# A hand-synchronised Bass kernel for a gated cross-attention and feed-forward block, with split-precision matmuls, pipelined over pairs of batch items

A Trainium2 kernel in raw Bass, reviewed for correctness before it was run.

## The reference

~~~python
import numpy as np
import jax
import jax.numpy as jnp
def _softmax(x, axis=-1):
    return jax.nn.softmax(x, axis=axis)
def _gelu(x):
    return jax.nn.gelu(x, approximate=True)
def _silu(x):
    return jax.nn.silu(x)
def _sigmoid(x):
    return jax.nn.sigmoid(x)
def _layernorm(x, axis=-1, eps=1e-05):
    m = jnp.mean(x, axis=axis, keepdims=True)
    v = jnp.var(x, axis=axis, keepdims=True)
    return (x - m) / jnp.sqrt(v + eps)
def _scatter_add(tgt, idx, src, axis=0):
    return tgt.at[idx].add(src)
def _segment_sum(src, seg, n):
    return jax.ops.segment_sum(src, seg, n)
kernel_name = 'mk_flamingo_gated_d1_seqx_r8_08dbc1'
def setup_inputs(seed: int=0):
    np.random.seed(seed)
    _w = jnp.asarray
    def _rec_inputs():
        import jax
        import jax.numpy as jnp
        _rk = jax.random.key(seed)
        x = 0.0001212 + 1 * jax.random.normal(jax.random.fold_in(_rk, 1), (8, 128, 512), jnp.float32)
        _lenS = 128 - jax.random.randint(jax.random.fold_in(_rk, 7), (8,), 0, max(1, 128 // 4) + 1, jnp.int32)
        _lenS2 = 128 - jax.random.randint(jax.random.fold_in(_rk, 8), (8,), 0, max(1, 128 // 4) + 1, jnp.int32)
        _ctx_4096P = jax.random.normal(jax.random.fold_in(_rk, 11), (8, 16, 512), jnp.float32)
        _ctx_4096c = jax.random.dirichlet(jax.random.fold_in(_rk, 511), 0.3 * jnp.ones((16,), jnp.float32), (8, 128))
        _ctx_4096t = jnp.einsum('bsk,bkd->bsd', _ctx_4096c, _ctx_4096P)
        _ctx_4096t = _ctx_4096t * jax.lax.rsqrt(jnp.mean(jnp.square(_ctx_4096t)) + 1e-12) * 0.953939
        ctx_4096 = -0.000125008 + 0.999885 * (_ctx_4096t + 0.3 * jax.random.normal(jax.random.fold_in(_rk, 611), (8, 128, 512), jnp.float32))
        _g = jax.random.normal(jax.random.fold_in(_rk, 9001), (2, 1), jnp.float32)
        _g = jnp.sign(_g) * jnp.maximum(jnp.abs(_g), 1.0) + (_g == 0) * 1.0
        g_xattn = _g[0]
        g_ffn = _g[1]
        return (x, ctx_4096, g_xattn, g_ffn)
    x, ctx_4096, g_xattn, g_ffn = _rec_inputs()
    def _L0_xattn_setup():
        import jax, jax.numpy as jnp
        import numpy as np
        N, C, S = (16, 64, 512)
        rng = jax.random.key(seed)
        k1, k2, k3 = jax.random.split(rng, 3)
        return {'key': jax.random.normal(k1, (N, C, S), dtype=jnp.float32), 'value': jax.random.normal(k2, (N, C, S), dtype=jnp.float32), 'query': jax.random.normal(k3, (N, C, S), dtype=jnp.float32)}
    _L0_xattn_all = _L0_xattn_setup()
    _L0_xattn_in = {k: v for k, v in _L0_xattn_all.items() if k in ()}
    del _L0_xattn_all
    def _L0_ffn_setup():
        import jax, jax.numpy as jnp
        import numpy as np
        HID, INT, LAT, NE, K = (512, 1024, 256, 8, 2)
        LN_EPS = 1e-05
        def _layernorm(x, gamma, beta):
            mu = jnp.mean(x, axis=-1, keepdims=True)
            var = jnp.var(x, axis=-1, keepdims=True)
            return (x - mu) * jax.lax.rsqrt(var + LN_EPS) * gamma + beta
        key = jax.random.key(seed)
        ks = jax.random.split(key, 8)
        s = lambda d: 1.0 / np.sqrt(d)
        return {'hidden_states': jax.random.normal(ks[0], (4, 256, HID), jnp.float32), 'gate_w': jax.random.normal(ks[1], (HID, NE), jnp.float32) * s(HID), 'up_w': jax.random.normal(ks[2], (HID, INT), jnp.float32) * s(HID), 'down_w': jax.random.normal(ks[3], (INT, HID), jnp.float32) * s(INT), 'fc1_w': jax.random.normal(ks[4], (HID, LAT), jnp.float32) * s(HID), 'fc2_w': jax.random.normal(ks[5], (LAT, HID), jnp.float32) * s(LAT), 'expert_w': jax.random.normal(ks[6], (LAT, LAT), jnp.float32), 'ln_gamma': jnp.ones((HID,), jnp.float32), 'ln_beta': jnp.zeros((HID,), jnp.float32)}
    _L0_ffn_all = _L0_ffn_setup()
    _L0_ffn_in = {k: v for k, v in _L0_ffn_all.items() if k in ('gate_w', 'up_w', 'down_w', 'fc1_w', 'fc2_w', 'expert_w', 'ln_gamma', 'ln_beta')}
    del _L0_ffn_all
    return {'x': x, 'ctx_4096': ctx_4096, 'g_xattn': g_xattn, 'g_ffn': g_ffn, 'L0_ffn_gate_w': _L0_ffn_in['gate_w'], 'L0_ffn_up_w': _L0_ffn_in['up_w'], 'L0_ffn_down_w': _L0_ffn_in['down_w'], 'L0_ffn_fc1_w': _L0_ffn_in['fc1_w'], 'L0_ffn_fc2_w': _L0_ffn_in['fc2_w'], 'L0_ffn_expert_w': _L0_ffn_in['expert_w'], 'L0_ffn_ln_gamma': _L0_ffn_in['ln_gamma'], 'L0_ffn_ln_beta': _L0_ffn_in['ln_beta']}
def reference(x, ctx_4096, g_xattn, g_ffn, L0_ffn_gate_w, L0_ffn_up_w, L0_ffn_down_w, L0_ffn_fc1_w, L0_ffn_fc2_w, L0_ffn_expert_w, L0_ffn_ln_gamma, L0_ffn_ln_beta):
    import jax
    import jax.numpy as jnp
    def _L0_xattn_ref(key, value, query):
        import jax, jax.numpy as jnp
        import numpy as np
        N, C, S = (16, 64, 512)
        KC = key.shape[1]
        sim = jnp.einsum('ncs,nds->ncd', key, query) * KC ** (-0.5)
        sim = jax.nn.softmax(sim, axis=1)
        context = jnp.einsum('ncd,nds->ncs', sim, value)
        return context
    def _L0_ffn_ref(hidden_states, gate_w, up_w, down_w, fc1_w, fc2_w, expert_w, ln_gamma, ln_beta):
        import jax, jax.numpy as jnp
        import numpy as np
        HID, INT, LAT, NE, K = (512, 1024, 256, 8, 2)
        LN_EPS = 1e-05
        def _layernorm(x, gamma, beta):
            mu = jnp.mean(x, axis=-1, keepdims=True)
            var = jnp.var(x, axis=-1, keepdims=True)
            return (x - mu) * jax.lax.rsqrt(var + LN_EPS) * gamma + beta
        logits = jnp.einsum('bsh,he->bse', hidden_states, gate_w)
        routing_weights, selected_experts = jax.lax.top_k(logits, K)
        h = jax.nn.relu(jnp.einsum('bsh,hi->bsi', hidden_states, up_w)) ** 2
        shared_out = jnp.einsum('bsi,ih->bsh', h, down_w)
        x_latent = jnp.einsum('bsh,hl->bsl', hidden_states, fc1_w)
        expert_out = jnp.einsum('bsl,lm->bsm', x_latent, expert_w)
        moe_out = expert_out * jnp.sum(routing_weights, axis=-1, keepdims=True)
        routed_out = jnp.einsum('bsl,lh->bsh', moe_out, fc2_w)
        return _layernorm(shared_out + routed_out, ln_gamma, ln_beta)
    x = x + jnp.tanh(g_xattn[0]) * _L0_xattn_ref(ctx_4096, ctx_4096, _layernorm(x, axis=-1))
    x = x + jnp.tanh(g_ffn[0]) * _L0_ffn_ref(_layernorm(x, axis=-1), L0_ffn_gate_w, L0_ffn_up_w, L0_ffn_down_w, L0_ffn_fc1_w, L0_ffn_fc2_w, L0_ffn_expert_w, L0_ffn_ln_gamma, L0_ffn_ln_beta)
    return x
_drawn_inputs = setup_inputs
def setup_inputs(seed=0):
    import zlib
    import numpy as np
    out = dict(_drawn_inputs(seed))
    spreads = {'L0_ffn_ln_gamma': (1.0, 0.2), 'L0_ffn_ln_beta': (0.0, 0.1)}
    factors = {}
    for name, (base, spread) in spreads.items():
        noise = np.random.default_rng([zlib.crc32(name.encode()), seed]).standard_normal(out[name].shape)
        drawn = base * np.exp(spread * noise) if base else spread * noise
        out[name] = jnp.asarray(drawn.astype(out[name].dtype))
    for name, factor in factors.items():
        out[name] = (out[name] * factor).astype(out[name].dtype)
    return out
~~~

## The kernel

A first version; none has passed the check yet.

The kernel computes the whole block on one core. Attention of pair `n = g + 1` is interleaved with the feed-forward part of pair `g`, so that every engine has work while another waits. Each matmul operand is split into a rounded F32R part and an F32R remainder, and three products recover close to fp32 accuracy. The routed path is folded once into `W = fc1 @ expert @ fc2`, and the tanh gates are folded into the attention probabilities, gamma and beta. Ordering between engines is by explicit semaphores, and many of the wait values follow `nth(n, b)`.

~~~python
from contextlib import ExitStack
import concourse.bass as bass
from concourse import mybir
F32 = mybir.dt.float32
F32R = mybir.dt.float32r
ALU = mybir.AluOpType
ACT = mybir.ActivationFunctionType
AX = mybir.AxisListType
P = 128
PAIR = 2
EPS = 1e-5
RING = 4
def flamingo_block(nc, x, ctx_in, g_xattn, g_ffn, gate_w, up_w, down_w, fc1_w, fc2_w, expert_w,
                   ln_gamma, ln_beta, out):
    BATCH, TOK, HID = x.shape
    INNER = up_w.shape[1]
    LAT = fc1_w.shape[1]
    NE = gate_w.shape[1]
    KH = HID // P
    KI = INNER // P
    KL = LAT // P
    GROUPS = BATCH // PAIR
    GT = PAIR * TOK
    UPS = KI // PAIR
    SCALE = float(TOK) ** -0.5
    assert TOK == P and HID == 512 and GT * PAIR == 512 and NE == 8
    def nth(n, b):
        return PAIR * n + b + 1
    def is_first(g):
        return isinstance(g, int) and g == 0
    stack = ExitStack()
    with stack:
        def sb(name, shape, dt=F32):
            return stack.enter_context(nc.sbuf_tensor(name, shape, dt))
        def bank(name):
            return stack.enter_context(nc.psum_tensor(name, [P, 512], F32))
        def sem(name):
            return stack.enter_context(nc.semaphore(name))
        up_bank = [bank("up_bank0"), bank("up_bank1")]
        down_bank = [bank("down_bank0"), bank("down_bank1")]
        routed_bank = bank("routed_bank")
        ctx_bank = bank("ctx_bank")
        tok_bank = bank("tok_bank")
        small_bank = bank("small_bank")
        xs = sb("xs", [P, BATCH, HID])
        ctx = sb("ctx", [P, PAIR, HID])
        v_hi = sb("v_hi", [P, PAIR, HID], F32R)
        v_lo = sb("v_lo", [P, PAIR, HID], F32R)
        ctxT_hi = sb("ctxT_hi", [P, PAIR, KH, TOK], F32R)
        ctxT_lo = sb("ctxT_lo", [P, PAIR, KH, TOK], F32R)
        qT_hi = sb("qT_hi", [P, PAIR, KH, TOK], F32R)
        qT_lo = sb("qT_lo", [P, PAIR, KH, TOK], F32R)
        normed = sb("normed", [P, PAIR, HID])
        hT_hi = sb("hT_hi", [P, KH, GT], F32R)
        hT_lo = sb("hT_lo", [P, KH, GT], F32R)
        act2 = sb("act2", [P, 2, PAIR, GT])
        act2_hi = sb("act2_hi", [P, KI, GT], F32R)
        act2_lo = sb("act2_lo", [P, KI, GT], F32R)
        y = sb("y", [P, PAIR, HID])
        probs = sb("probs", [P, PAIR, TOK])
        probs_hi = sb("probs_hi", [P, PAIR, TOK], F32R)
        probs_lo = sb("probs_lo", [P, PAIR, TOK], F32R)
        raw = sb("raw", [P, RING, 1024])
        up_hi = sb("up_hi", [P, UPS, KH, PAIR * P], F32R)
        up_lo = sb("up_lo", [P, UPS, KH, PAIR * P], F32R)
        down_hi = sb("down_hi", [P, KI, HID], F32R)
        down_lo = sb("down_lo", [P, KI, HID], F32R)
        W_hi = sb("W_hi", [P, KH, HID], F32R)
        W_lo = sb("W_lo", [P, KH, HID], F32R)
        lat_hi = sb("lat_hi", [P, KL, HID], F32R)
        lat_lo = sb("lat_lo", [P, KL, HID], F32R)
        expert_hi = sb("expert_hi", [P, KL, LAT], F32R)
        expert_lo = sb("expert_lo", [P, KL, LAT], F32R)
        fc2_hi = sb("fc2_hi", [P, KL, HID], F32R)
        fc2_lo = sb("fc2_lo", [P, KL, HID], F32R)
        gate = sb("gate", [P, KH, NE])
        gate_hl = sb("gate_hl", [P, KH, 2, NE], F32R)
        gamma = sb("gamma", [P, HID])
        beta = sb("beta", [P, HID])
        gates = sb("gates", [P, 2])
        ident = sb("ident", [P, P])
        neg_half = sb("neg_half", [P, 1])
        LNS = ("x", "x1", "y")
        stats = {k: sb(f"stats_{k}", [P, PAIR, 6]) for k in LNS}
        moments = {k: sb(f"moments_{k}", [P, PAIR, 2]) for k in LNS}
        rstd = {k: sb(f"rstd_{k}", [P, PAIR, 1]) for k in LNS}
        neg_max = sb("neg_max", [P, PAIR, 1])
        exp_sum = sb("exp_sum", [P, PAIR, 1])
        exp_inv = sb("exp_inv", [P, PAIR, 1])
        row_max = sb("row_max", [P, PAIR, 1])
        logits = sb("logits", [P, PAIR, NE])
        top8 = sb("top8", [P, PAIR, 8])
        route = sb("route", [P, PAIR])
        x_loaded = [sem(f"x_loaded{b}") for b in range(PAIR)]
        ctx_loaded = [sem(f"ctx_loaded{b}") for b in range(PAIR)]
        gates_loaded = sem("gates_loaded")
        gate_loaded = sem("gate_loaded")
        affine_loaded = sem("affine_loaded")
        PIECES = ["fc1", "expert", "fc2"] + [f"up{j}" for j in range(UPS)] + [f"down{j}" for j in range(UPS)]
        raw_loaded = {k: sem(f"{k}_loaded") for k in PIECES}
        out_stored = sem("out_stored")
        ident_zeroed = sem("ident_zeroed")
        ident_ready = sem("ident_ready")
        half_ready = sem("half_ready")
        tanh_ready = sem("tanh_ready")
        affine_ready = sem("affine_ready")
        hi_ready = {k: sem(f"{k}_hi_ready") for k in PIECES[1:]}
        lo_ready = {k: sem(f"{k}_lo_ready") for k in PIECES[1:]}
        gate_hi_ready = sem("gate_hi_ready")
        gate_lo_ready = sem("gate_lo_ready")
        fc1T_made = sem("fc1T_made")
        fc1T_hi_ready = sem("fc1T_hi_ready")
        fc1T_lo_ready = sem("fc1T_lo_ready")
        latW_made = sem("latW_made")
        latW_hi_ready = sem("latW_hi_ready")
        latW_lo_ready = sem("latW_lo_ready")
        W_made = sem("W_made")
        W_hi_ready = sem("W_hi_ready")
        W_lo_ready = sem("W_lo_ready")
        stats_ready = {k: sem(f"stats_{k}_ready") for k in LNS}
        moments_ready = {k: sem(f"moments_{k}_ready") for k in LNS}
        var_ready = {k: sem(f"var_{k}_ready") for k in LNS}
        rstd_ready = {k: sem(f"rstd_{k}_ready") for k in LNS}
        q_ready = sem("q_ready")
        v_hi_ready = sem("v_hi_ready")
        v_lo_ready = sem("v_lo_ready")
        ctxT_made = sem("ctxT_made")
        ctxT_hi_ready = sem("ctxT_hi_ready")
        ctxT_lo_ready = sem("ctxT_lo_ready")
        qT_made = sem("qT_made")
        qT_hi_ready = sem("qT_hi_ready")
        qT_lo_ready = sem("qT_lo_ready")
        scores_made = sem("scores_made")
        row_max_ready = sem("row_max_ready")
        neg_max_ready = sem("neg_max_ready")
        exp_ready = sem("exp_ready")
        exp_inv_ready = sem("exp_inv_ready")
        probs_ready = sem("probs_ready")
        probs_hi_ready = sem("probs_hi_ready")
        probs_lo_ready = sem("probs_lo_ready")
        attended = sem("attended")
        x1_ready = sem("x1_ready")
        h_ready = sem("h_ready")
        hT_made = sem("hT_made")
        hT_hi_ready = sem("hT_hi_ready")
        hT_lo_ready = sem("hT_lo_ready")
        up_made = sem("up_made")
        relu_ready = sem("relu_ready")
        square_ready = sem("square_ready")
        act2_hi_ready = sem("act2_hi_ready")
        act2_lo_ready = sem("act2_lo_ready")
        logits_made = sem("logits_made")
        logits_ready = sem("logits_ready")
        top_ready = sem("top_ready")
        route_ready = sem("route_ready")
        routed_made = sem("routed_made")
        scaled_ready = sem("scaled_ready")
        down_made = sem("down_made")
        y_ready = sem("y_ready")
        x1_beta_ready = sem("x1_beta_ready")
        y_gamma_ready = sem("y_gamma_ready")
        out_ready = sem("out_ready")
        def flat(t, *at):
            v = t[(slice(None),) + at]
            return v.rearrange("p a b -> p (a b)") if len(v.shape) == 3 else v
        piece = {
            "fc1": (fc1_w.rearrange("(k p) l -> p k l", p=P), raw[:, 0, 0:KH * LAT], None, None),
            "expert": (expert_w.rearrange("(k p) l -> p k l", p=P), raw[:, 1, 0:KL * LAT],
                       flat(expert_hi), flat(expert_lo)),
            "fc2": (fc2_w.rearrange("(k p) n -> p k n", p=P), raw[:, 2, 0:KL * HID],
                    flat(fc2_hi), flat(fc2_lo)),
        }
        for j in range(UPS):
            piece[f"up{j}"] = (up_w.rearrange("(k p) i -> p k i", p=P)[:, :, j * PAIR * P:(j + 1) * PAIR * P],
                               raw[:, (3 + j) % RING, 0:KH * PAIR * P], flat(up_hi, j), flat(up_lo, j))
            piece[f"down{j}"] = (down_w.rearrange("(k p) n -> p k n", p=P)[:, PAIR * j:PAIR * (j + 1), :],
                                 raw[:, (3 + UPS + j) % RING, 0:PAIR * HID],
                                 flat(down_hi, slice(PAIR * j, PAIR * (j + 1))),
                                 flat(down_lo, slice(PAIR * j, PAIR * (j + 1))))
        def f32(ap):
            return ap.bitcast(F32)
        def tokens(b):
            return slice(b * TOK, (b + 1) * TOK)
        block = stack.enter_context(nc.Block())
        @block.sync
        def _(sp):
            def load_x(n, b):
                if not is_first(n):
                    sp.wait_ge(stats_ready["x"], nth(n, b) - PAIR)
                sp.dma_start(xs[:, PAIR * n + b, :], x[PAIR * n + b]).then_inc(x_loaded[b], 16)
            def load_ctx(n, b):
                if not is_first(n):
                    sp.wait_ge(v_hi_ready, nth(n, b) - PAIR)
                    sp.wait_ge(v_lo_ready, nth(n, b) - PAIR)
                    sp.wait_ge(ctxT_made, nth(n, b) - PAIR)
                sp.dma_start(ctx[:, b, :], ctx_in[PAIR * n + b]).then_inc(ctx_loaded[b], 16)
            def load_piece(k):
                at = PIECES.index(k)
                if at >= RING:
                    before = PIECES[at - RING]
                    if before == "fc1":
                        sp.wait_ge(fc1T_made, KL)
                    else:
                        sp.wait_ge(hi_ready[before], 1)
                        sp.wait_ge(lo_ready[before], 1)
                src, dst, _, _ = piece[k]
                sp.dma_start(dst.rearrange("p (k n) -> p k n", k=src.shape[1]), src).then_inc(raw_loaded[k], 16)
            def store(g, b):
                sp.wait_ge(out_ready, nth(g, b))
                sp.dma_start(out[PAIR * g + b], xs[:, PAIR * g + b, :]).then_inc(out_stored, 16)
            load_x(0, 0)
            load_ctx(0, 0)
            load_x(0, 1)
            load_ctx(0, 1)
            for g_at, g_in in enumerate((g_xattn, g_ffn)):
                sp.dma_start(gates[:, g_at:g_at + 1], g_in.rearrange("(a d) -> a d", a=1).to_broadcast([P, 1])
                             ).then_inc(gates_loaded, 16)
            for k in PIECES[:5]:
                load_piece(k)
            sp.dma_start(gate[:], gate_w.rearrange("(k p) e -> p k e", p=P)).then_inc(gate_loaded, 16)
            for k in PIECES[5:7]:
                load_piece(k)
            load_x(1, 0)
            load_ctx(1, 0)
            load_x(1, 1)
            load_ctx(1, 1)
            for k in PIECES[7:]:
                load_piece(k)
            for t, src in ((gamma, ln_gamma), (beta, ln_beta)):
                sp.dma_start(t[:], src.rearrange("(a d) -> a d", a=1).to_broadcast([P, HID])
                             ).then_inc(affine_loaded, 16)
            with sp.Fori(0, GROUPS - 2) as g:
                for b in range(PAIR):
                    sp.wait_ge(stats_ready["x"], PAIR * g + b + 1 + PAIR)
                    sp.dma_start(xs[:, PAIR * g + 2 * PAIR + b, :], x[PAIR * g + 2 * PAIR + b]
                                 ).then_inc(x_loaded[b], 16)
                    load_ctx(g + 2, b)
                for b in range(PAIR):
                    store(g, b)
            for g in range(GROUPS - 2, GROUPS):
                for b in range(PAIR):
                    store(g, b)
            sp.wait_ge(out_stored, 16 * BATCH)
        @block.tensor
        def _(pe):
            def product(to, parts, first, last):
                mm = None
                for at, (a_hi, a_lo, b_hi, b_lo) in enumerate(parts):
                    begins, ends = first and at == 0, last and at == len(parts) - 1
                    pe.matmul(to, a_hi, b_hi, start=begins, stop=False)
                    pe.matmul(to, a_hi, b_lo, start=False, stop=False)
                    mm = pe.matmul(to, a_lo, b_hi, start=False, stop=ends)
                return mm
            def transposed(to, src, made):
                for k in range(KH):
                    mm = pe.transpose(to[:, k * P:(k + 1) * P], src[:, k * P:(k + 1) * P], ident[:])
                mm.then_inc(made, 1)
            def transpose_ctx(n, b):
                pe.wait_ge(ctx_loaded[b], 16 * (n + 1))
                if b:
                    pe.wait_ge(ctxT_lo_ready, nth(n, b) - 1)
                elif not is_first(n):
                    pe.wait_ge(x1_ready, nth(n, b) - 1)
                transposed(ctx_bank, ctx[:, b, :], ctxT_made)
            def transpose_q(n, b):
                pe.wait_ge(q_ready, nth(n, b))
                if b:
                    pe.wait_ge(qT_lo_ready, nth(n, b) - 1)
                elif not is_first(n):
                    pe.wait_ge(hT_lo_ready, nth(n, b) - 1)
                transposed(tok_bank, normed[:, b, :], qT_made)
            def scores(n, b):
                pe.wait_ge(qT_lo_ready, nth(n, b))
                pe.wait_ge(ctxT_lo_ready, nth(n, b))
                if b == 0 and not is_first(n):
                    pe.wait_ge(exp_ready, nth(n, b) - 1)
                if b == 1 and is_first(n):
                    pe.wait_ge(exp_ready, nth(n, b) - 1)
                if b == 1 and not is_first(n):
                    pe.wait_ge(logits_ready, n)
                product(small_bank[:, 0:TOK],
                        [(qT_hi[:, b, k, :], qT_lo[:, b, k, :], ctxT_hi[:, b, k, :], ctxT_lo[:, b, k, :])
                         for k in range(KH)], True, True).then_inc(scores_made, 1)
            def attend(n, b):
                pe.wait_ge(probs_lo_ready, nth(n, b))
                pe.wait_ge(v_lo_ready, nth(n, b))
                pe.wait_ge(v_hi_ready, nth(n, b))
                if b:
                    pe.wait_ge(x1_ready, nth(n, b) - 1)
                else:
                    pe.wait_ge(ctxT_lo_ready, nth(n, b) + 1)
                product(ctx_bank[:], [(probs_hi[:, b, :], probs_lo[:, b, :], v_hi[:, b, :], v_lo[:, b, :])],
                        True, True).then_inc(attended, 1)
            def transpose_h(n, b):
                pe.wait_ge(h_ready, nth(n, b))
                if b:
                    pe.wait_ge(hT_lo_ready, nth(n, b) - 1)
                else:
                    pe.wait_ge(qT_lo_ready, nth(n, b) + 1)
                transposed(tok_bank, normed[:, b, :], hT_made)
            def transpose_fc1():
                pe.wait_ge(raw_loaded["fc1"], 16)
                for c in range(KL):
                    for k in range(KH):
                        mm = pe.transpose(up_bank[c][:, k * P:(k + 1) * P],
                                          raw[:, 0, k * LAT + c * P:k * LAT + (c + 1) * P], ident[:])
                    mm.then_inc(fc1T_made, 1)
            def fc1_expert():
                pe.wait_ge(fc1T_lo_ready, KL)
                pe.wait_ge(hi_ready["expert"], 1)
                pe.wait_ge(lo_ready["expert"], 1)
                for c in range(KL):
                    product(down_bank[c][:],
                            [(expert_hi[:, k, c * P:(c + 1) * P], expert_lo[:, k, c * P:(c + 1) * P],
                              lat_hi[:, k, :], lat_lo[:, k, :]) for k in range(KL)], True, True
                            ).then_inc(latW_made, 1)
            W_bank = [down_bank[0], down_bank[1], routed_bank, down_bank[0]]
            def make_W(c):
                if c == 0:
                    pe.wait_ge(latW_lo_ready, KL)
                    pe.wait_ge(hi_ready["fc2"], 1)
                    pe.wait_ge(lo_ready["fc2"], 1)
                if c == 3:
                    pe.wait_ge(W_lo_ready, 1)
                product(W_bank[c][:],
                        [(lat_hi[:, k, c * P:(c + 1) * P], lat_lo[:, k, c * P:(c + 1) * P],
                          fc2_hi[:, k, :], fc2_lo[:, k, :]) for k in range(KL)], True, True
                        ).then_inc(W_made, 1)
            def up(g, j):
                if j == 0:
                    pe.wait_ge(hT_lo_ready, nth(g, PAIR - 1))
                if not is_first(g) or j >= 2:
                    pe.wait_ge(relu_ready, UPS * g + j + 1 - 2)
                elif j == 0:
                    pe.wait_ge(fc1T_lo_ready, KL)
                pe.wait_ge(hi_ready[f"up{j}"], 1)
                pe.wait_ge(lo_ready[f"up{j}"], 1)
                for c in range(PAIR):
                    mm = product(up_bank[j % 2][:, c * GT:(c + 1) * GT],
                                 [(up_hi[:, j, k, c * P:(c + 1) * P], up_lo[:, j, k, c * P:(c + 1) * P],
                                   hT_hi[:, k, :], hT_lo[:, k, :]) for k in range(KH)], True, True)
                mm.then_inc(up_made, 1)
            def router(g, scores_read):
                pe.wait_ge(exp_ready, scores_read)
                pe.wait_ge(gate_lo_ready, 1)
                for b in range(PAIR):
                    to = small_bank[:, 2 * NE * b:2 * NE * (b + 1)]
                    for k in range(KH):
                        pe.matmul(to, hT_hi[:, k, tokens(b)], gate_hl[:, k, :, :].rearrange("p a e -> p (a e)"),
                                  start=(k == 0), stop=False)
                        mm = pe.matmul(to[:, 0:NE], hT_lo[:, k, tokens(b)], gate_hl[:, k, 0, :],
                                       start=False, stop=(k == KH - 1))
                mm.then_inc(logits_made, 1)
            def routed(g, b):
                if b == 0:
                    pe.wait_ge(W_lo_ready, KH)
                if b or not is_first(g):
                    pe.wait_ge(scaled_ready, nth(g, b) - 1)
                product(routed_bank[:],
                        [(hT_hi[:, k, tokens(b)], hT_lo[:, k, tokens(b)], W_hi[:, k, :], W_lo[:, k, :])
                         for k in range(KH)], True, True).then_inc(routed_made, 1)
            def down(g, b, half):
                if half == 0 and not is_first(g):
                    pe.wait_ge(y_ready, nth(g, b) - PAIR)
                for j in range(half * UPS // 2, (half + 1) * UPS // 2):
                    pe.wait_ge(act2_lo_ready, UPS * g + j + 1)
                    pe.wait_ge(hi_ready[f"down{j}"], 1)
                    pe.wait_ge(lo_ready[f"down{j}"], 1)
                    mm = product(down_bank[b][:],
                                 [(act2_hi[:, i, tokens(b)], act2_lo[:, i, tokens(b)],
                                   down_hi[:, i, :], down_lo[:, i, :]) for i in range(PAIR * j, PAIR * (j + 1))],
                                 j == 0, j == UPS - 1)
                if half == 1:
                    mm.then_inc(down_made, 1)
            def both(g):
                n = g + 1
                up(g, 0)
                transpose_ctx(n, 0)
                up(g, 1)
                transpose_q(n, 0)
                transpose_ctx(n, 1)
                up(g, 2)
                transpose_q(n, 1)
                scores(n, 0)
                up(g, 3)
                router(g, nth(n, 0))
                routed(g, 0)
                scores(n, 1)
                attend(n, 0)
                routed(g, 1)
                attend(n, 1)
                down(g, 0, 0)
                transpose_h(n, 0)
                down(g, 0, 1)
                down(g, 1, 0)
                transpose_h(n, 1)
                down(g, 1, 1)
            pe.wait_ge(ident_ready, 1)
            transpose_ctx(0, 0)
            transpose_q(0, 0)
            transpose_ctx(0, 1)
            transpose_q(0, 1)
            transpose_fc1()
            scores(0, 0)
            scores(0, 1)
            fc1_expert()
            attend(0, 0)
            make_W(0)
            attend(0, 1)
            make_W(1)
            transpose_h(0, 0)
            make_W(2)
            transpose_h(0, 1)
            make_W(3)
            both(0)
            with pe.Fori(1, GROUPS - 1) as g:
                both(g)
            g = GROUPS - 1
            for j in range(UPS):
                up(g, j)
            router(g, BATCH)
            for b in range(PAIR):
                routed(g, b)
            for b in range(PAIR):
                down(g, b, 0)
                down(g, b, 1)
        @block.scalar
        def _(act):
            def copied(to, src, ready):
                act.activation(to, src, ACT.Identity).then_inc(ready, 1)
            def split_hi(k):
                act.wait_ge(raw_loaded[k], 16)
                copied(piece[k][2], piece[k][1], hi_ready[k])
            def ctxT_hi_part(n, b):
                act.wait_ge(ctxT_made, nth(n, b))
                if not is_first(n):
                    act.wait_ge(scores_made, nth(n, b) - PAIR)
                copied(flat(ctxT_hi, b), ctx_bank[:], ctxT_hi_ready)
            def qT_hi_part(n, b):
                act.wait_ge(qT_made, nth(n, b))
                if not is_first(n):
                    act.wait_ge(scores_made, nth(n, b) - PAIR)
                copied(flat(qT_hi, b), tok_bank[:], qT_hi_ready)
            def exponentials(n, b):
                act.wait_ge(neg_max_ready, nth(n, b))
                if not is_first(n):
                    act.wait_ge(probs_lo_ready, nth(n, b) - PAIR)
                act.activation(probs[:, b, :], small_bank[:, 0:TOK], ACT.Exp, bias=neg_max[:, b, :], scale=SCALE,
                               accum_out=exp_sum[:, b, :]).then_inc(exp_ready, 1)
            def hT_hi_part(n, b):
                act.wait_ge(hT_made, nth(n, b))
                if not is_first(n):
                    act.wait_ge(routed_made, nth(n, b) - PAIR)
                copied(hT_hi[:, :, tokens(b)], tok_bank[:].rearrange("p (k t) -> p k t", k=KH), hT_hi_ready)
            def relu_squared(g, j):
                at = act2[:, j % 2, :, :].rearrange("p a t -> p (a t)")
                act.wait_ge(up_made, UPS * g + j + 1)
                if not is_first(g) or j >= 2:
                    act.wait_ge(act2_lo_ready, UPS * g + j + 1 - 2)
                act.activation(at, up_bank[j % 2][:], ACT.Relu).then_inc(relu_ready, 1)
                act.wait_ge(relu_ready, UPS * g + j + 1)
                act.activation(at, at, ACT.Square).then_inc(square_ready, 1)
            def scaled(g, b):
                act.wait_ge(routed_made, nth(g, b))
                act.wait_ge(route_ready, g + 1)
                if not is_first(g):
                    act.wait_ge(out_ready, nth(g, b) - PAIR)
                act.activation(y[:, b, :], routed_bank[:], ACT.Identity, scale=route[:, b:b + 1]
                               ).then_inc(scaled_ready, 1)
            def both(g, extra=()):
                n = g + 1
                relu_squared(g, 0)
                ctxT_hi_part(n, 0)
                split_some(extra, 0)
                relu_squared(g, 1)
                qT_hi_part(n, 0)
                ctxT_hi_part(n, 1)
                split_some(extra, 1)
                relu_squared(g, 2)
                qT_hi_part(n, 1)
                exponentials(n, 0)
                split_some(extra, 2)
                relu_squared(g, 3)
                split_some(extra, 3)
                scaled(g, 0)
                exponentials(n, 1)
                scaled(g, 1)
                hT_hi_part(n, 0)
                hT_hi_part(n, 1)
            def split_some(extra, at):
                if extra:
                    split_hi(extra[at])
            act.wait_ge(gates_loaded, 32)
            act.activation(gates[:], gates[:], ACT.Tanh).then_inc(tanh_ready, 1)
            ctxT_hi_part(0, 0)
            qT_hi_part(0, 0)
            ctxT_hi_part(0, 1)
            qT_hi_part(0, 1)
            split_hi("expert")
            for c in range(KL):
                act.wait_ge(fc1T_made, c + 1)
                copied(lat_hi[:, c, :], up_bank[c][:], fc1T_hi_ready)
            exponentials(0, 0)
            exponentials(0, 1)
            split_hi("fc2")
            split_hi("up0")
            for c in range(KL):
                act.wait_ge(latW_made, KL)
                copied(lat_hi[:, c, :], down_bank[c][:], latW_hi_ready)
            split_hi("up1")
            for c in range(2):
                act.wait_ge(W_made, c + 1)
                copied(W_hi[:, c, :], down_bank[c][:], W_hi_ready)
            hT_hi_part(0, 0)
            act.wait_ge(W_made, 3)
            copied(W_hi[:, 2, :], routed_bank[:], W_hi_ready)
            split_hi("up2")
            hT_hi_part(0, 1)
            act.wait_ge(W_made, 4)
            copied(W_hi[:, 3, :], down_bank[0][:], W_hi_ready)
            split_hi("up3")
            both(0, [f"down{j}" for j in range(UPS)])
            with act.Fori(1, GROUPS - 1) as g:
                both(g)
            g = GROUPS - 1
            for j in range(UPS):
                relu_squared(g, j)
            for b in range(PAIR):
                scaled(g, b)
        @block.vector
        def _(dve):
            def rest(to, whole, hi, ready):
                dve.tensor_tensor(to, whole, f32(hi), ALU.subtract).then_inc(ready, 1)
            def split_lo(k):
                dve.wait_ge(hi_ready[k], 1)
                rest(piece[k][3], piece[k][1], piece[k][2], lo_ready[k])
            def layernorm_stats(k, src, g, b):
                dve.bn_stats(stats[k][:, b, :], src).then_inc(stats_ready[k], 1)
                dve.wait_ge(stats_ready[k], nth(g, b))
                dve.wait_ge(stats_ready[k], nth(g, b))
                dve.bn_aggr(moments[k][:, b, :], stats[k][:, b, :]).then_inc(moments_ready[k], 1)
                dve.wait_ge(moments_ready[k], nth(g, b))
                dve.tensor_scalar(rstd[k][:, b, :], moments[k][:, b, 1:2], EPS, None, ALU.add
                                  ).then_inc(var_ready[k], 1)
            def q_stats(n, b):
                dve.wait_ge(x_loaded[b], 16 * (n + 1))
                layernorm_stats("x", xs[:, PAIR * n + b, :], n, b)
            def make_q(n, b):
                dve.wait_ge(rstd_ready["x"], nth(n, b))
                if not is_first(n):
                    dve.wait_ge(hT_made, nth(n, b) - PAIR)
                dve.tensor_scalar(normed[:, b, :], xs[:, PAIR * n + b, :], moments["x"][:, b, 0:1],
                                  rstd["x"][:, b, :], ALU.subtract, ALU.mult).then_inc(q_ready, 1)
            def v_hi_part(n, b):
                dve.wait_ge(ctx_loaded[b], 16 * (n + 1))
                if not is_first(n):
                    dve.wait_ge(attended, nth(n, b) - PAIR)
                dve.tensor_copy(v_hi[:, b, :], ctx[:, b, :]).then_inc(v_hi_ready, 1)
            def ctxT_lo_part(n, b):
                dve.wait_ge(ctxT_hi_ready, nth(n, b))
                rest(flat(ctxT_lo, b), ctx_bank[:], flat(ctxT_hi, b), ctxT_lo_ready)
            def qT_lo_part(n, b):
                dve.wait_ge(qT_hi_ready, nth(n, b))
                rest(flat(qT_lo, b), tok_bank[:], flat(qT_hi, b), qT_lo_ready)
            def score_max(n, b):
                dve.wait_ge(scores_made, nth(n, b))
                dve.tensor_reduce(row_max[:, b, :], small_bank[:, 0:TOK], AX.X, ALU.max).then_inc(row_max_ready, 1)
                dve.wait_ge(row_max_ready, nth(n, b))
                dve.tensor_scalar(neg_max[:, b, :], row_max[:, b, :], -SCALE, None, ALU.mult
                                  ).then_inc(neg_max_ready, 1)
            def make_probs(n, b):
                dve.wait_ge(exp_ready, nth(n, b))
                dve.reciprocal(exp_inv[:, b, :], exp_sum[:, b, :]).then_inc(exp_inv_ready, 1)
                dve.wait_ge(exp_inv_ready, nth(n, b))
                if is_first(n):
                    dve.wait_ge(tanh_ready, 1)
                dve.tensor_scalar(probs[:, b, :], probs[:, b, :], exp_inv[:, b, :], gates[:, 0:1],
                                  ALU.mult, ALU.mult).then_inc(probs_ready, 1)
                dve.wait_ge(probs_ready, nth(n, b))
                if not is_first(n):
                    dve.wait_ge(attended, nth(n, b) - PAIR)
                dve.tensor_copy(probs_hi[:, b, :], probs[:, b, :]).then_inc(probs_hi_ready, 1)
                dve.wait_ge(probs_hi_ready, nth(n, b))
                rest(probs_lo[:, b, :], probs[:, b, :], probs_hi[:, b, :], probs_lo_ready)
            def make_x1(n, b):
                at = xs[:, PAIR * n + b, :]
                dve.wait_ge(attended, nth(n, b))
                dve.tensor_tensor(at, at, ctx_bank[:], ALU.add).then_inc(x1_ready, 1)
                dve.wait_ge(x1_ready, nth(n, b))
                layernorm_stats("x1", at, n, b)
            def make_h(n, b):
                dve.wait_ge(rstd_ready["x1"], nth(n, b))
                dve.wait_ge(qT_made, nth(n, b))
                dve.tensor_scalar(normed[:, b, :], xs[:, PAIR * n + b, :], moments["x1"][:, b, 0:1],
                                  rstd["x1"][:, b, :], ALU.subtract, ALU.mult).then_inc(h_ready, 1)
            def hT_lo_part(n, b):
                dve.wait_ge(hT_hi_ready, nth(n, b))
                rest(hT_lo[:, :, tokens(b)], tok_bank[:].rearrange("p (k t) -> p k t", k=KH),
                     hT_hi[:, :, tokens(b)], hT_lo_ready)
            def square_parts(g, j):
                src = act2[:, j % 2, :, :].rearrange("p a t -> p (a t)")
                hi = flat(act2_hi, slice(PAIR * j, PAIR * (j + 1)))
                lo = flat(act2_lo, slice(PAIR * j, PAIR * (j + 1)))
                dve.wait_ge(square_ready, UPS * g + j + 1)
                if j == 0 and not is_first(g):
                    dve.wait_ge(down_made, PAIR * g)
                dve.tensor_copy(hi, src).then_inc(act2_hi_ready, 1)
                dve.wait_ge(act2_hi_ready, UPS * g + j + 1)
                rest(lo, src, hi, act2_lo_ready)
            def router_weight(g):
                dve.wait_ge(logits_made, g + 1)
                dve.tensor_reduce(logits[:].rearrange("p b e -> p (b e)").rearrange("p (b e) -> p b e", b=PAIR),
                                  small_bank[:, 0:PAIR * 2 * NE].rearrange("p (b a e) -> p b e a", b=PAIR, a=2),
                                  AX.X, ALU.add).then_inc(logits_ready, 1)
                for b in range(PAIR):
                    dve.wait_ge(logits_ready, g + 1)
                    dve.wait_ge(logits_ready, g + 1)
                    dve.max(top8[:, b, :], logits[:, b, :]).then_inc(top_ready, 1)
                dve.wait_ge(top_ready, PAIR * g + PAIR)
                if not is_first(g):
                    dve.wait_ge(scaled_ready, PAIR * g)
                dve.tensor_reduce(route[:], top8[:, :, 0:2], AX.X, ALU.add).then_inc(route_ready, 1)
            def make_y(g, b):
                dve.wait_ge(down_made, nth(g, b))
                dve.wait_ge(scaled_ready, nth(g, b))
                dve.tensor_tensor(y[:, b, :], y[:, b, :], down_bank[b][:], ALU.add).then_inc(y_ready, 1)
                dve.wait_ge(y_ready, nth(g, b))
                layernorm_stats("y", y[:, b, :], g, b)
            def make_out(g, b):
                at = xs[:, PAIR * g + b, :]
                if is_first(g) and b == 0:
                    dve.wait_ge(affine_ready, 2)
                dve.scalar_tensor_tensor(out=y[:, b, :], in0=y[:, b, :], scalar=moments["y"][:, b, 0:1],
                                         in1=gamma[:], op0=ALU.subtract, op1=ALU.mult).then_inc(y_gamma_ready, 1)
                dve.wait_ge(y_gamma_ready, nth(g, b))
                dve.wait_ge(x1_beta_ready, nth(g, b))
                dve.wait_ge(rstd_ready["y"], nth(g, b))
                dve.scalar_tensor_tensor(out=at, in0=y[:, b, :], scalar=rstd["y"][:, b, :], in1=at,
                                         op0=ALU.mult, op1=ALU.add).then_inc(out_ready, 1)
            def both(g):
                n = g + 1
                q_stats(n, 0)
                v_hi_part(n, 0)
                make_q(n, 0)
                q_stats(n, 1)
                ctxT_lo_part(n, 0)
                square_parts(g, 0)
                make_q(n, 1)
                v_hi_part(n, 1)
                qT_lo_part(n, 0)
                ctxT_lo_part(n, 1)
                square_parts(g, 1)
                qT_lo_part(n, 1)
                score_max(n, 0)
                square_parts(g, 2)
                make_probs(n, 0)
                router_weight(g)
                square_parts(g, 3)
                score_max(n, 1)
                make_x1(n, 0)
                make_probs(n, 1)
                make_h(n, 0)
                make_x1(n, 1)
                hT_lo_part(n, 0)
                make_h(n, 1)
                make_y(g, 0)
                make_out(g, 0)
                hT_lo_part(n, 1)
                make_y(g, 1)
                make_out(g, 1)
            q_stats(0, 0)
            q_stats(0, 1)
            make_q(0, 0)
            make_q(0, 1)
            v_hi_part(0, 0)
            v_hi_part(0, 1)
            ctxT_lo_part(0, 0)
            qT_lo_part(0, 0)
            ctxT_lo_part(0, 1)
            qT_lo_part(0, 1)
            for c in range(KL):
                dve.wait_ge(fc1T_hi_ready, c + 1)
                rest(lat_lo[:, c, :], up_bank[c][:], lat_hi[:, c, :], fc1T_lo_ready)
            split_lo("expert")
            score_max(0, 0)
            score_max(0, 1)
            make_probs(0, 0)
            make_probs(0, 1)
            dve.wait_ge(gate_loaded, 16)
            dve.tensor_copy(gate_hl[:, :, 0, :], gate[:]).then_inc(gate_hi_ready, 1)
            dve.wait_ge(gate_hi_ready, 1)
            rest(gate_hl[:, :, 1, :], gate[:], gate_hl[:, :, 0, :], gate_lo_ready)
            make_x1(0, 0)
            for c in range(KL):
                dve.wait_ge(latW_hi_ready, c + 1)
                rest(lat_lo[:, c, :], down_bank[c][:], lat_hi[:, c, :], latW_lo_ready)
            make_x1(0, 1)
            make_h(0, 0)
            make_h(0, 1)
            split_lo("up0")
            for c in range(2):
                dve.wait_ge(W_hi_ready, c + 1)
                rest(W_lo[:, c, :], down_bank[c][:], W_hi[:, c, :], W_lo_ready)
            hT_lo_part(0, 0)
            dve.wait_ge(W_hi_ready, 3)
            rest(W_lo[:, 2, :], routed_bank[:], W_hi[:, 2, :], W_lo_ready)
            hT_lo_part(0, 1)
            dve.wait_ge(W_hi_ready, 4)
            rest(W_lo[:, 3, :], down_bank[0][:], W_hi[:, 3, :], W_lo_ready)
            split_lo("up2")
            both(0)
            with dve.Fori(1, GROUPS - 1) as g:
                both(g)
            g = GROUPS - 1
            for j in range(UPS):
                square_parts(g, j)
            router_weight(g)
            for b in range(PAIR):
                make_y(g, b)
                make_out(g, b)
        @block.gpsimd
        def _(pool):
            def split_lo(k):
                pool.wait_ge(hi_ready[k], 1)
                pool.tensor_tensor(piece[k][3], piece[k][1], f32(piece[k][2]), ALU.subtract
                                   ).then_inc(lo_ready[k], 1)
            def inverse_root(k, g, b):
                pool.wait_ge(var_ready[k], nth(g, b))
                pool.tensor_tensor(rstd[k][:, b, :], rstd[k][:, b, :], neg_half[:], ALU.pow
                                   ).then_inc(rstd_ready[k], 1)
            def v_lo_part(n, b):
                pool.wait_ge(v_hi_ready, nth(n, b))
                pool.tensor_tensor(v_lo[:, b, :], ctx[:, b, :], f32(v_hi[:, b, :]), ALU.subtract
                                   ).then_inc(v_lo_ready, 1)
            def add_beta(n, b):
                pool.wait_ge(h_ready, nth(n, b))
                if is_first(n) and b == 0:
                    pool.wait_ge(affine_ready, 2)
                at = xs[:, PAIR * n + b, :]
                pool.tensor_tensor(at, at, beta[:], ALU.add).then_inc(x1_beta_ready, 1)
            def both(g, extra=()):
                n = g + 1
                inverse_root("x", n, 0)
                v_lo_part(n, 0)
                inverse_root("x", n, 1)
                v_lo_part(n, 1)
                for k in extra:
                    split_lo(k)
                inverse_root("x1", n, 0)
                inverse_root("x1", n, 1)
                add_beta(n, 0)
                inverse_root("y", g, 0)
                add_beta(n, 1)
                inverse_root("y", g, 1)
            pool.memset(neg_half[:], -0.5).then_inc(half_ready, 1)
            pool.memset(ident[:], 0.0).then_inc(ident_zeroed, 1)
            pool.wait_ge(ident_zeroed, 1)
            pool.affine_select(out=ident[:], in_=ident[:], compare_op=ALU.not_equal, fill=1.0, base=0,
                               pattern=[[-1, P]], channel_multiplier=1).then_inc(ident_ready, 1)
            pool.wait_ge(half_ready, 1)
            inverse_root("x", 0, 0)
            inverse_root("x", 0, 1)
            v_lo_part(0, 0)
            v_lo_part(0, 1)
            split_lo("fc2")
            inverse_root("x1", 0, 0)
            inverse_root("x1", 0, 1)
            split_lo("up1")
            split_lo("up3")
            pool.wait_ge(affine_loaded, 32)
            pool.wait_ge(tanh_ready, 1)
            for t in (gamma, beta):
                pool.tensor_scalar(t[:], t[:], gates[:, 1:2], None, ALU.mult).then_inc(affine_ready, 1)
            add_beta(0, 0)
            add_beta(0, 1)
            both(0, [f"down{j}" for j in range(UPS)])
            with pool.Fori(1, GROUPS - 1) as g:
                both(g)
            g = GROUPS - 1
            for b in range(PAIR):
                inverse_root("y", g, b)
_INS = ["x", "ctx_4096", "g_xattn", "g_ffn", "L0_ffn_gate_w", "L0_ffn_up_w", "L0_ffn_down_w", "L0_ffn_fc1_w",
        "L0_ffn_fc2_w", "L0_ffn_expert_w", "L0_ffn_ln_gamma", "L0_ffn_ln_beta"]
def kernel(**inputs):
    import numpy as _np
    import concourse.bacc as _bacc
    from concourse import mybir as _mybir
    from concourse.bass_utils import run_bass_kernel_spmd as _run
    nc = _bacc.Bacc("TRN2", target_bir_lowering=False, num_devices=1)
    arrays, args = {}, []
    for name in _INS:
        a = _np.ascontiguousarray(inputs[name])
        arrays[f"in_{name}_dram"] = a
        args.append(nc.dram_tensor(f"in_{name}_dram", a.shape, _mybir.dt.from_np(a.dtype), kind="ExternalInput").ap())
    shape = inputs["x"].shape
    args.append(nc.dram_tensor("out_dram", shape, _mybir.dt.float32, kind="ExternalOutput").ap())
    flamingo_block(nc, *args)
    r = _run(nc, [arrays], core_ids=[0])
    return r.results[0]["out_dram"]
~~~

## The check

The check is the build for the chip, then a run in the instruction-level simulator with its race detector on. The run must end, and the outputs must be finite and agree with the reference within bounds. The ways it can end:

A. it passes
B. a data race: two accesses to the same memory (SBUF, PSUM or DRAM) that nothing orders, a PSUM bank conflict among them
C. a semaphore race: a wait that different increments can meet, or an increment or clear that is not ordered with a wait and can change what the wait sees
D. deadlock or hang: instructions wait on each other for ever, whether the build finds the cycle, the simulator stops, or the run times out
E. NaN or inf turns up in an output or on the way
F. wrong values: finite, but they differ from the reference by more than the check allows
G. a read of memory that was never written or still holds another tile's data, or an access out of bounds
H. the build refuses the kernel: no space, an operand or instruction that the hardware rules do not allow, or a check of the builder such as low-precision accumulation
I. the chip stops the program with an error

## The review, before the run

PSUM banks carry the most risk: eight banks, three engines.
- `ctx_bank`: `transpose_ctx(n,0)` waits `x1_ready` 2n, `transpose_ctx(n,1)` waits `ctxT_lo_ready` 2n+1, `attend(n,0)` waits it at 2n+2, and `attend(n,1)` waits `x1_ready` 2n+1. The remainder pass follows ACT's copy through `ctxT_hi_ready`, so the two readers never overlap.
- `tok_bank` has the same chain through `qT_lo_ready` and `hT_lo_ready`.
- `small_bank`: `scores(n,0)` waits `exp_ready` 2n, `router` waits 2n+1, and `scores(n,1)` waits `logits_ready` n. The last router waits 8. DVE's max precedes the exponential through `neg_max_ready`.
- `up_bank`: `relu_ready` UPS*g+j-1 is the use two steps back. The first use waits `fc1T_lo_ready` KL.
- `down_bank` and `routed_bank`: `make_W(3)` waits `W_lo_ready` 1, and `routed(0,0)` waits 4 before any `down`. Later trips wait `y_ready` and `scaled_ready`.

Accumulation bits: in `router` the start for b=1 clears the bank's bits only after the b=0 group is complete. Columns 8:16 get no matmul with `stop`; the Trainium skill's PSUM page says that flag has no effect on the chip. `down` is split around `transpose_h`, which writes another bank.

SBUF reuse:
- `ctx` reloads after `v_hi_ready`, `v_lo_ready` and `ctxT_made` of the previous pair, which covers all three readers.
- `normed`: `make_h` waits `qT_made`; `make_q` waits `hT_made`.
- `hT`: overwritten after `routed_made` of the same half, which PE issues after all `up` and `router` reads.
- `act2_hi` and `act2_lo` wait `down_made` 2g. `y` waits `out_ready`, and `route` waits `scaled_ready`.
- `v_hi` waits `attended`, which itself required `v_lo_ready`.
- `raw` slots equal piece index mod 4; each reload waits both split parts, or `fc1T_made` for fc1.
- `xs` has one slot per item. Pool's `add_beta` follows `h_ready`, and `make_out` waits `x1_beta_ready`.

Same-engine read-after-write is fenced throughout (`relu_ready`, `probs_ready`, `y_gamma_ready`, `top_ready`). The doubled waits on `stats_ready` and `logits_ready` are redundant and harmless.

Semaphores: about 106. Each `x_loaded[b]` and `ctx_loaded[b]` has one DMA in flight, because the next load waits for the consumers of the previous one. `gates_loaded` and `affine_loaded` are waited at their full 32, and `out_stored` at 128.

Deadlock: the prologue was traced. SP's `up1` needs only `fc1T_made`. `make_W(0)` needs `latW_lo_ready`, which DVE issues before it waits in `make_x1(0,1)`. Pool's `split_lo("up3")` needs ACT after `W_made` 4, which needs nothing later from Pool. SP reaches gamma and beta once up3 is split. `both(0)`, one loop trip and the tail also advance. SP's loop loads items 4 to 7, the last index being 2*1+4+1=7.

Space: the tensors add up to about 204.3 KiB per partition. The skill's SBUF page gives about 208 KiB usable, so it fits with a few KiB left.

Mathematics: scores are [d, c] with the softmax over c, matching `axis=1`. `attend` contracts over d. `lat` holds fc1 transposed, then (fc1·expert) transposed, so `make_W` yields [hid, n]. Logits sum three of the four split terms; the dropped low-by-low term is negligible. The maximum of eight followed by a sum of two equals the top-2 sum. 512 columns fit one `bn_stats` to the six-value form.

Operand rules: no Pool access to PSUM, at most one PSUM input per DVE instruction, all operands from partition 0, and every F32R operand written through an F32R tensor. The `pow` on Pool takes a positive variance plus EPS.

Least trusted are the builder interfaces: register-valued waits and slices inside each engine's `Fori`, narrow F32R matmuls in `router`, and the tight SBUF budget. No line shown contradicts them.

Chances: A 0.66, B 0.08, C 0.03, D 0.05, E 0.02, F 0.05, G 0.02, H 0.08, I 0.01.
Forecast: A.

## The result

The version passed the check.

## Why

No earlier try and no run with a part left out is shown. The pass shows that the whole is ordered and accurate enough for this check; the line-by-line account below comes from reading the code.

**Banks with several users.** `small_bank` carries scores and router logits.
- `scores(n,0)` waits `exp_ready` 2n, so both exponentials of the previous pair have read it.
- `router(g, nth(n, 0))` waits 2n+1, and `scores(n,1)` then waits `logits_ready` n, which equals g+1.
- With `exp_ready` 2n+1 at `scores(n,1)` in place of the logits wait, its first `start=True` could overwrite the logits before `router_weight(g)` read them.

`ctx_bank` is passed on by `x1_ready` and `ctxT_lo_ready`. Waiting on the `_lo` semaphore is enough because the remainder pass runs only after ACT's copy. In `transpose_ctx(n,1)`, a wait on `ctxT_hi_ready` alone would let PE write while DVE still reads the bank.

**Weights folded in place.** `lat_hi` first holds fc1 transposed and is then overwritten with the fc1·expert product, also transposed. Both `fc1_expert` products read both of its chunks, so ACT waits `act.wait_ge(latW_made, KL)` before either copy. A wait of c + 1 would let the first copy overwrite data that the second product still reads.

**Prologue order.** In code order PE has `attend(0, 0)`, `make_W(0)`, `attend(0, 1)`. DVE has `make_x1(0, 0)`, the two `latW_lo_ready` subtractions, `make_x1(0, 1)`. `make_W(0)` waits for those subtractions. If `make_x1(0, 1)` stood before them, DVE would wait for the second `attended` while PE waited in `make_W(0)`, and neither could move.

**Reuse across trips.** GROUPS is 4, so the compute loops run with g = 1 and 2, between `both(0)` and a tail with g = 3.
- `act2` has two slots and UPS is 4, so the count two steps back, UPS*g + j − 1, stays right across a pair boundary.
- `hT_hi` is overwritten only after `routed_made` of the same half. PE issues that product after every `up` and `router` of the pair.
- `y` waits for `out_ready` of the same half one pair earlier.

**DMA counts.** Each `x_loaded[b]` and `ctx_loaded[b]` has at most one DMA in flight, because the next load waits for a consumer that waited for the previous one. `gates_loaded` and `affine_loaded` take two loads each and are waited only at 32.

**Accumulation and numerics.** The two `router` groups share a bank, but the b = 0 group is finished before the b = 1 start clears the written-bits, so nothing partial is lost. Three products per pair of split operands leave out only the low-by-low product. The softmax runs over the columns of the [d, c] scores, as `axis=1` asks.

**Not settled.** Nothing shows the error margin, which waits could be removed (the doubled ones look redundant), or how the kernel behaves at other shapes. All of these are not run.

## On a chip

The simulator pass leaves open the accuracy on silicon of the ScalarE functions and of the F32R rounding on which the hi/lo split rests; the Trainium skill's ScalarE page measures `Exp` off by up to 165 ULP for inputs in [1,2), and nothing shown covers the F32R rounding or the Pool `pow`. Nothing shown gives a run or a time on a chip.

## The review in hindsight

The forecast was right. The deciding step was going through the banks with numbers, above all `small_bank` and `ctx_bank`, and then tracing the prologue order of `make_W(0)` against `make_x1(0,1)`. The sum of about 204.3 KiB per partition against about 208 KiB usable also closed the space question with a figure.

There is one real gap. The review explains what `lat` holds at each stage but does not check the in-place overwrite as a hazard. The line that makes it safe, `act.wait_ge(latW_made, KL)`, is not named, although a count of c + 1 there would have been a race. It also says nothing of same-engine write-after-read, such as `rstd["x"]` being rewritten by the next `q_stats` after `make_q` read it. There a semaphore chain stands between the two: `make_q` raises `q_ready`, PE's `transpose_q` waits for it and raises `qT_made`, and `make_h` on DVE waits for that before the next `q_stats`.

## What to carry to other kernels

In a hand-synchronised kernel, list the users of each PSUM bank in the producer's order and check that every new write is ordered after every reader of the previous use, and that readers on different engines are ordered with each other, with real counts for the first, middle and last trips. Where a buffer is overwritten with a product computed from itself, the overwrite must wait for every matmul that reads the old contents, not only for the one that produced the chunk being copied. Where two accumulation groups share a bank, finish one before the other's start flag: the Trainium skill's PSUM page says that the flag clears the written-bits over the whole bank in the quadrants it touches.
